# A change to a kernel

A Trainium2 kernel in raw Bass. Each change is traced through the code before it is run; then its result is given, and at the end why.

## The inputs

From the reference program:

~~~python
kernel_name = 'mk_adaln_attn_ffn_d1_seqx_r8_4dcc5e'
~~~

The reference program's inputs, by name, type and shape:

~~~text
x: float32 [2, 512, 128]
cond_1024: float32 [2, 128]
L0_cond_Wx: float32 [128, 512]
L0_cond_Wh: float32 [128, 512]
L0_cond_b: float32 [512]
L0_attn_W_qkv: float32 [128, 384]
L0_attn_b_qkv: float32 [384]
L0_attn_ln_w: float32 [128]
L0_attn_ln_b: float32 [128]
L0_cond2_W_z: float32 [128, 128]
L0_cond2_U_z: float32 [128, 128]
L0_cond2_C_z: float32 [128, 128]
L0_cond2_b_z: float32 [128]
L0_cond2_W_r: float32 [128, 128]
L0_cond2_U_r: float32 [128, 128]
L0_cond2_C_r: float32 [128, 128]
L0_cond2_b_r: float32 [128]
L0_cond2_W: float32 [128, 128]
L0_cond2_U: float32 [128, 128]
L0_cond2_C: float32 [128, 128]
L0_cond2_b: float32 [128]
L0_ffn_gate: float32 [128, 8]
L0_ffn_W1: float32 [8, 128, 256]
L0_ffn_b1: float32 [8, 256]
L0_ffn_W2: float32 [8, 256, 128]
L0_ffn_b2: float32 [8, 128]
~~~

## The kernel

This version passes the check below. Parts that the changes do not touch are left out, as marked.

~~~python
from contextlib import ExitStack
import concourse.bass as bass
from concourse import mybir
F32 = mybir.dt.float32
BF16 = mybir.dt.bfloat16
FP16 = mybir.dt.float16
ALU = mybir.AluOpType
ACT = mybir.ActivationFunctionType
AX = mybir.AxisListType
D = 128
SPAN = 32
LN_EPS = 1e-5
NE, HID = 8, 256
EULER = 2.718281828459045
HSCALE = 4096.0
PARTS_W, PARTS_H = 3, 2
PROD_FIRST = [(2, 0), (1, 0), (0, 0)]
PROD_SECOND = [(1, 1), (0, 1)]
PROD_X = [(2, 0), (1, 1), (0, 2), (1, 0), (0, 1), (0, 0)]
def adaln_kernel(nc: bass.Bass, t_in, out: bass.AP):
    B, T, _ = t_in["x"].shape
    C = SPAN
    NCH = T // C
    SEG = 2 * C
    NSEG = T // SEG
    LAG = 12
    FIRST = C + LAG
    R = C * B
    TOK = T * B
    NT = TOK // 128
    TILE = 128 // B
    KH = HID // 128
    HALF = 512
    assert TILE == SEG and KH == 2
    LH = 0
    GH = LH + 4 * D
    QKV = GH + 3 * D
    NSTATE = QKV + 3 * D
    LX = NSTATE
    GX = LX + 4 * D
    NW = GX + 3 * D
    SCORE_SCALE = 1.0 / float(D * SPAN) ** 0.5
    with ExitStack() as ctx:
        def sb(name, shape, dt=F32):
            return ctx.enter_context(nc.sbuf_tensor(name, shape, dt))
        def pb(name, shape=(128, 512)):
            return ctx.enter_context(nc.psum_tensor(name, list(shape), F32))
        def sem(name):
            return ctx.enter_context(nc.semaphore(name))
        wall = sb("wall", [128, NW])
        wrest = sb("wrest", [128, NW])
        wparts = sb("wparts", [128, PARTS_W, NW], BF16)
        cw = sb("cw", [128, 3 * D])
        condT = sb("condT", [128, B])
        xrows = sb("xrows", [R, NCH, D])
        xrest = sb("xrest", [128, TOK])
        xTparts = sb("xTparts", [128, 3, TOK + R], BF16)
        xchunk = sb("xchunk", [128, 3, R], BF16)
        ident = sb("ident", [128, 128])
        lnw = sb("lnw", [R, D])
        lnb = sb("lnb", [R, D])
        bqk = sb("bqk", [128, 2])
        bv = sb("bv", [2 * R, D])
        bias_in = sb("bias_in", [B, 7 * D])
        bias_sum = sb("bias_sum", [B, 7 * D])
        bias_rest = sb("bias_rest", [B, 7 * D])
        bias_p = sb("bias_p", [B, 7 * D], BF16)
        bias_rows = sb("bias_rows", [128, 7 * D], BF16)
        onehot = sb("onehot", [128, C, B], BF16)
        batch_rows = sb("batch_rows", [B, C * 2, B])
        mask = sb("mask", [128, R])
        neghalf = sb("neghalf", [R, 1])
        lstm_h = [sb(f"lstm_h{p}", [128, SEG + 1, B, 3], FP16) for p in range(PARTS_H)]
        l_gates = sb("l_gates", [128, 3, B, 3])
        l_g = sb("l_g", [128, B, 3])
        l_c = sb("l_c", [128, B, 3])
        g_mul = sb("g_mul", [128, B, 4])
        g_add = sb("g_add", [128, B, 4])
        gru_h1 = sb("gru_h1", [128, B, 4], FP16)
        gru_hf = sb("gru_hf", [128, SEG + 1, B, 4])
        gru_h2 = sb("gru_h2", [128, B], FP16)
        g_zc = sb("g_zc", [128, B])
        g_rh1 = sb("g_rh1", [128, B, 4], FP16)
        g_rh2 = sb("g_rh2", [128, B, 4], FP16)
        qT = sb("qT", [128, R])
        kT = sb("kT", [128, 2 * R])
        vrows = sb("vrows", [2 * R, D])
        sT = sb("sT", [2 * R, R])
        stats = sb("stats", [R, 6])
        aggr = sb("aggr", [R, 2])
        var_eps = sb("var_eps", [R, 1])
        rstd = sb("rstd", [R, 1])
        centred = sb("centred", [R, D])
        xln = sb("xln", [R, D])
        x2rows = sb("x2rows", [R, D])
        x2parts = [sb(f"x2parts{p}", [128, R], BF16) for p in range(3)]
        x2rest = sb("x2rest", [128, R])
        gathered = sb("gathered", [128, TILE, B])
        tile_h = sb("tile_h", [128, 128])
        gate_w = sb("gate_w", [128, NE])
        w1 = sb("w1", [128, NE, HID])
        w2 = sb("w2", [128, NE, KH, D])
        b1 = sb("b1", [128, NE, KH])
        b2 = sb("b2", [NE, D])
        logits = sb("logits", [128, NE])
# ... lines 106 to 131 left out
        def expert_banks(last):
            return (p_lstm[0], p_lstm[1]) if last else (p_a, p_b)
        tail_banks = p_lstm + p_r
        tail_out_banks = p_zc
# ... lines 136 to 139 left out
        SMALL = 8
# ... lines 141 to 160 left out
        def seg_sem(name):
            seg_sems.append(sem(name))
            return seg_sems[-1]
        lstm_h1_ready = seg_sem("lstm_h1_ready")
        lstm_h2_ready = seg_sem("lstm_h2_ready")
        lstm_pre_ready = seg_sem("lstm_pre_ready")
        lstm_sig_ready = seg_sem("lstm_sig_ready")
        lstm_g_ready = seg_sem("lstm_g_ready")
        lstm_fc_ready = seg_sem("lstm_fc_ready")
        lstm_c_ready = seg_sem("lstm_c_ready")
        lstm_tc_ready = seg_sem("lstm_tc_ready")
        gru_h1_ready = seg_sem("gru_h1_ready")
        gru_hf_ready = seg_sem("gru_hf_ready")
        gru_h2_ready = seg_sem("gru_h2_ready")
        gru_r_pre_ready = seg_sem("gru_r_pre_ready")
        gru_z_pre_ready = seg_sem("gru_z_pre_ready")
        gru_c_pre_ready = seg_sem("gru_c_pre_ready")
        gru_r_ready = seg_sem("gru_r_ready")
        gru_z_ready = seg_sem("gru_z_ready")
        gru_zc_ready = seg_sem("gru_zc_ready")
        gru_rh1_ready = seg_sem("gru_rh1_ready")
        gru_rh2_ready = seg_sem("gru_rh2_ready")
        gru_t_ready = seg_sem("gru_t_ready")
        xchunk_ready = seg_sem("xchunk_ready")
        xln_ready = seg_sem("xln_ready")
        q_pre_ready = seg_sem("q_pre_ready")
        k_pre_ready = seg_sem("k_pre_ready")
        v_pre_ready = seg_sem("v_pre_ready")
        q_ready = seg_sem("q_ready")
        k_ready = seg_sem("k_ready")
        v_ready = seg_sem("v_ready")
        s_pre_ready = seg_sem("s_pre_ready")
        s_ready = seg_sem("s_ready")
        o_ready = seg_sem("o_ready")
        ln_step = seg_sem("ln_step")
        var_ready = seg_sem("var_ready")
        rstd_ready = seg_sem("rstd_ready")
        x2_ready = seg_sem("x2_ready")
        x2T_ready = seg_sem("x2T_ready")
        x2_split = seg_sem("x2_split")
        x2p_ready = seg_sem("x2p_ready")
        keys_moved = seg_sem("keys_moved")
        values_moved = seg_sem("values_moved")
        lstm_in_used = seg_sem("lstm_in_used")
# ... lines 205 to 231 left out
        def w(part, col):
            return wparts[:, part, col:col + D]
        def seg_end(eng, n):
            eng.drain().then_inc(seg_done, 1)
            eng.wait_ge(seg_go, n + 1)
            eng.sem_inc(seg_entered, 1)
        def lstm_place(i):
            return i // C, i % C
        def gru_place(i):
            t = i - C - LAG + SEG
            return t // C % 2, t % C
        def before(i):
            return i if i else SEG
        def attentions(first, last):
            return [(C, 0)] if first else [(0, -1)] if last else [(0, -1), (C, 0)]
        def gru_steps(first, last):
            return range(FIRST, SEG) if first else range(C + LAG) if last else range(SEG)
        def expert_work(first, last):
            if first:
                return {}
            work = [("gates", 0, 0), ("bias", 0, 0)]
            for e in range(NE):
                work += [("hidden", e, j) for j in range(KH)] + [("out", e, j) for j in range(KH)]
            if last:
                steps = range(1, C + LAG)
            else:
                steps = list(range(LAG, C)) + [C + LAG] + list(range(C + LAG + 2, SEG))
            return dict(zip(steps, work))
        LOGITS = C + LAG + 1
        GATE_STEPS = {i: j for j, i in enumerate([LOGITS + 1, LOGITS + 2, LOGITS + 3] + list(range(LOGITS + 5, LOGITS + 16)))}
        @block.sync
        def _(sp):
            def load(dst, src, s):
                sp.dma_start(dst, src).then_inc(s, 16)
# ... lines 266 to 278 left out
            def end_segment(n):
                sp.wait_ge(seg_done, 4 * (n + 1))
                sp.sem_inc(seg_clearing, 1)
                sp.sem_clear(range(seg_sems[0].num, seg_sems[-1].num + 1))
                sp.drain().then_inc(seg_go, 1)
            def save_x2(n, first, last):
                for k, (_, c) in enumerate(attentions(first, last)):
                    sp.wait_ge(x2_ready, k + 1)
                    half = c % 2 * R
                    sp.dma_start(x2all[half:half + R, bass.ds(n + 1 + c, 1), :].rearrange("r n d -> r (n d)"),
                                 x2rows[:, :]).then_inc(x2_saved, 16)
            def slot(n):
                return x2all[:, bass.ds(n - 1, 1), :].rearrange("r n d -> r (n d)")
# ... lines 292 to 302 left out
            def store(lo, hi):
                for b in range(B):
                    sp.dma_start(out[b, lo * TILE:hi * TILE, :].rearrange("(k t) d -> t k d", t=TILE),
                                 x2all[b:128:B, lo + 1:hi + 1, :]).then_inc(stored, 16)
# ... lines 307 to 313 left out
        def _(pool):
# ... lines 315 to 327 left out
            pool.memset(vrows[0:R, :], 0.0)
            pool.memset(neghalf[:, :], -0.5)
            for x in lstm_h:
                pool.memset(x[:, :, :, :], 0.0)
            pool.memset(gru_h1[:, :, :], 0.0)
            pool.memset(gru_h2[:, :], 0.0)
            pool.memset(g_rh1[:, :, :], 0.0)
            pool.memset(gru_hf[:, FIRST, :, :], 0.0)
            pool.memset(xTparts[:, :, TOK:], 0.0)
            pool.memset(gathered[:, :, :], 0.0)
            pool.memset(x2all[:, 0, :], 0.0)
            pool.memset(gates[:, :], 0.0)
            pool.memset(euler[:, :], EULER)
            pool.memset(l_gates[:, :, :, :], 0.0)
            pool.memset(l_c[:, :, :], 0.0)
            pool.memset(l_g[:, :, :], 0.0)
            pool.memset(g_mul[:, :, :], 0.0)
            pool.memset(g_add[:, :, :], 0.0).then_inc(pool_step, 1)
            pool.wait_ge(pool_step, 7)
            pool.memset(lstm_h[0][:, :, :, 0], -HSCALE)
            pool.memset(g_rh1[:, :, 1], -1.0)
            pool.memset(g_add[:, :, 1], HSCALE).then_inc(consts_ready, 1)
            pool.wait_ge(consts_ready, 1)
            pool.wait_ge(mask_same, 1)
            pool.affine_select(out=mask[0:R, :], in_=mask[0:R, :], compare_op=ALU.is_gt, fill=0.0, base=0,
                               pattern=[[-1, R]], channel_multiplier=1).then_inc(mask_ready, 1)
            pool.affine_select(out=mask[R:2 * R, :], in_=mask[R:2 * R, :], compare_op=ALU.is_ge, fill=0.0, base=0,
                               pattern=[[1, R]], channel_multiplier=-1).then_inc(mask_ready, 1)
            def segment(n, first, last):
                atts = attentions(first, last)
                def residual(k):
                    if k:
                        pool.wait_ge(x2_ready, k)
                    pool.tensor_tensor(xln[:, :], xrows[:, bass.ds(2 * n + atts[k][1], 1), :].rearrange("r n d -> r (n d)"),
                                       lnb[:, :], ALU.add).then_inc(xln_ready, 1)
                    pool.wait_ge(xln_ready, k + 1)
                def next_inputs(k):
                    if k:
                        pool.wait_ge(lstm_in_used, k)
                    pool.tensor_copy(xchunk[:, :, :], xTparts[:, :, bass.ds((2 * n + 1 + k) * R, R)]).then_inc(xchunk_ready, 1)
                def inv_std(k):
                    pool.wait_ge(var_ready, k + 1)
                    pool.tensor_tensor(rstd[:, :], var_eps[:, :], neghalf[:, :], ALU.pow).then_inc(rstd_ready, 1)
                    pool.wait_ge(rstd_ready, k + 1)
                def gather(lo, hi, step):
                    pool.tensor_copy(gathered[:, step:step + hi - lo, :], gru_hf[:, lo + 1:hi + 1, :, 3]).then_inc(gathering, 1)
                if not first:
                    pool.tensor_copy(tile_h[:, :], gathered[:, :, :].rearrange("p t b -> p (t b)")).then_inc(tile_moved, 1)
                    pool.wait_ge(tile_moved, 1)
                    gather(FIRST, SEG, 0)
                if not last:
                    next_inputs(0)
# ... lines 380 to 382 left out
                inv_std(0)
                if not first and not last:
                    next_inputs(1)
                if not first:
                    pool.wait_ge(gru_hf_ready, C)
                    gather(0, C, SEG - FIRST)
                    if not last:
                        residual(1)
                        inv_std(1)
                    pool.wait_ge(gru_hf_ready, C + LAG)
                    gather(C, C + LAG, SEG - LAG)
                if not first and not last:
                    pool.wait_ge(gate_step, 3)
                    pool.tensor_tensor(exps[:, :], euler[:, :], expo[:, :], ALU.pow).then_inc(exps_ready, 1)
# ... lines 397 to 410 left out
        def _(act):
# ... lines 412 to 418 left out
            def small(dst, src):
                act.dma_start(dst, src).then_inc(small_in, 16)
                return 1
# ... lines 422 to 431 left out
            def query(k):
                act.wait_ge(q_pre_ready, k)
                act.activation(qT[:, :], p_a[:, 0:R], ACT.Identity, bias=bqk[:, 0:1]).then_inc(q_ready, 1)
            def move_keys(k):
                act.wait_ge(s_pre_ready, k)
                act.activation(kT[:, 0:R], kT[:, R:2 * R], ACT.Copy).then_inc(keys_moved, 1)
            def move_values(k):
                act.wait_ge(o_ready, k)
                act.activation(vrows[0:R, :], vrows[R:2 * R, :], ACT.Copy).then_inc(values_moved, 1)
            side = {1: query, 4: move_keys, 5: move_values}
            def relu(e, j, last):
                act.wait_ge(hid_pre, KH * e + j + 1)
                act.activation(hidden[:, j, :], expert_banks(last)[0][:, 0:128], ACT.Relu, bias=b1[:, e, j:j + 1],
                               scale=1.0 / HSCALE).then_inc(hid_ready, 1)
            def segment(n, first, last):
# ... lines 447 to 449 left out
                for i in range(C + LAG if last else SEG):
# ... lines 451 to 456 left out
                    if i in steps:
                        s = i - steps[0] + 1
                        c, t = gru_place(i)
                        act.wait_ge(gru_r_pre_ready, s)
                        act.activation(gru_hf[:, before(i), :, 2], r_pre[c][:, t, :], ACT.Sigmoid).then_inc(gru_r_ready, 1)
                        act.wait_ge(gru_z_pre_ready, s)
                        act.activation(g_zc[:, :], zc_pre[c][:, t, 0, :], ACT.Sigmoid, scale=-1.0).then_inc(gru_zc_ready, 1)
                        act.activation(g_mul[:, :, 2], zc_pre[c][:, t, 0, :], ACT.Sigmoid).then_inc(gru_z_ready, 1)
                    if not last:
                        c, t = lstm_place(i)
# ... lines 467 to 469 left out
                        act.activation(l_g[:, :, 1], p_lstm[c][:, j + 3 * B:j + 4 * B], ACT.Tanh).then_inc(lstm_g_ready, 1)
                    if i in steps:
                        c, t = gru_place(i)
                        act.wait_ge(gru_c_pre_ready, s)
                        act.activation(g_mul[:, :, 3], zc_pre[c][:, t, 1, :], ACT.Tanh).then_inc(gru_t_ready, 1)
                    if not last:
                        act.wait_ge(lstm_c_ready, i + 1)
# ... lines 477 to 491 left out
        def _(dve):
            def link(ins, n=[0]):
                n[0] += 1
                ins.then_inc(dve_step, 1)
                dve.wait_ge(dve_step, n[0])
            def split3(parts, src, rest, scale=None):
                if scale is None:
                    link(dve.tensor_copy(parts[0], src))
                    link(dve.tensor_tensor(rest, src, parts[0], ALU.subtract))
                else:
                    link(dve.tensor_scalar(parts[0], src, scale, None, ALU.mult))
                    link(dve.scalar_tensor_tensor(out=rest, in0=src, scalar=scale, in1=parts[0],
                                                  op0=ALU.mult, op1=ALU.subtract))
                link(dve.tensor_copy(parts[1], rest))
                return dve.tensor_tensor(parts[2], rest, parts[1], ALU.subtract)
            def split_w(lo, hi, scale=None):
                return split3([wparts[:, p, lo:hi] for p in range(3)], wall[:, lo:hi], wrest[:, lo:hi], scale)
            link(dve.memset(bias_rows[:, :], 0.0))
            link(dve.memset(top[:, :], -1.0))
            dve.wait_ge(lstm_w_in, 32)
            split_w(LX, LX + 4 * D).then_inc(lstm_w_ready, 1)
            for h in range(TOK // HALF):
                dve.wait_ge(xT_pre, (h + 1) * (HALF // R))
                ins = split3([xTparts[:, p, h * HALF:(h + 1) * HALF] for p in range(3)], xT_bank[h][:, :],
                             xrest[:, h * HALF:(h + 1) * HALF])
                link(ins)
            link(dve.tensor_copy(xchunk[:, :, :], xTparts[:, :, 0:R]))
            dve.sem_inc(xT_ready, 1)
            split_w(LH, LH + 4 * D, 1.0 / HSCALE).then_inc(lstm_w_ready, 1)
            dve.wait_ge(small_in, 16 * SMALL)
            dve.wait_ge(vz_pre, 1)
            link(dve.tensor_copy(bias_sum[:, 0:4 * D], bias_in[:, 0:4 * D]))
            link(dve.tensor_tensor(bias_sum[:, 4 * D:7 * D], p_vz[0:B, 0:3 * D], bias_in[:, 4 * D:7 * D], ALU.add))
            link(dve.tensor_copy(bias_p[:, :], bias_sum[:, :]))
            link(dve.tensor_copy(bias_rows[0:B, :], bias_p[:, :]))
            link(dve.tensor_tensor(bias_rest[:, :], bias_sum[:, :], bias_p[:, :], ALU.subtract))
            link(dve.tensor_copy(bias_p[:, :], bias_rest[:, :]))
            link(dve.tensor_copy(bias_rows[32:32 + B, :], bias_p[:, :]))
            dve.tensor_tensor(bias_rows[64:64 + B, :], bias_rest[:, :], bias_p[:, :], ALU.subtract).then_inc(bias_ready, 1)
            dve.wait_ge(same_pre, 1)
            dve.tensor_scalar(mask[:, :], p_same[:, 0:R], SCORE_SCALE, None, ALU.mult).then_inc(mask_same, 1)
            dve.wait_ge(rest_w_in, 16 * 7)
            link(split_w(GH, NSTATE, 1.0 / HSCALE))
            split_w(GX, NW).then_inc(rest_w_ready, 1)
            dve.wait_ge(consts_ready, 1)
            dve.wait_ge(mask_ready, 2)
            def scan(out_, mul, op, other):
                def flat(x):
                    return x.rearrange("p b k -> p (b k)")
                return dve.tensor_tensor_scan(flat(out_), flat(mul), flat(other), 0.0, ALU.mult, op)
            def gru_gates(i, s):
                was = gru_hf[:, before(i), :, :]
                dve.wait_ge(gru_r_ready, s)
                dve.tensor_tensor(g_rh1[:, :, 3], was[:, :, 2], was[:, :, 3], ALU.mult).then_inc(gru_rh1_ready, 1)
                dve.wait_ge(gru_zc_ready, s)
                dve.tensor_tensor(g_add[:, :, 3], g_zc[:, :], was[:, :, 3], ALU.mult)
                dve.wait_ge(gru_rh1_ready, s)
                scan(g_rh2[:, :, :], was, ALU.subtract, g_rh1[:, :, :]).then_inc(gru_rh2_ready, 1)
            def gru_state(i, s, kept):
                if kept and i == FIRST:
                    dve.wait_ge(gathering, 1)
                dve.wait_ge(gru_t_ready, s)
                scan(gru_h1[:, :, :], g_mul[:, :, :], ALU.add, g_add[:, :, :]).then_inc(gru_h1_ready, 1)
                scan(gru_hf[:, i + 1, :, :], g_mul[:, :, :], ALU.add, g_add[:, :, :]).then_inc(gru_hf_ready, 1)
                dve.wait_ge(gru_hf_ready, s)
                dve.tensor_tensor(gru_h2[:, :], gru_hf[:, i + 1, :, 3], gru_h1[:, :, 3], ALU.subtract).then_inc(gru_h2_ready, 1)
            def lstm_cell(i):
                dve.wait_ge(lstm_sig_ready, i + 1)
                dve.tensor_tensor(l_gates[:, 0, :, 1], l_gates[:, 1, :, 0], l_c[:, :, 1], ALU.mult).then_inc(lstm_fc_ready, 1)
                dve.wait_ge(lstm_fc_ready, i + 1)
                dve.wait_ge(lstm_g_ready, i + 1)
                scan(l_c[:, :, :], l_g[:, :, :], ALU.add, l_gates[:, 0, :, :]).then_inc(lstm_c_ready, 1)
            l_out = l_gates[:, :, :, :].rearrange("p g b k -> p (g b k)")[:, 2 * 3 * B - 1:3 * 3 * B - 1]
            def lstm_state(i):
                dve.wait_ge(lstm_tc_ready, i + 1)
                dve.scalar_tensor_tensor(out=lstm_h[0][:, i + 1, :, 2], in0=l_gates[:, 2, :, 0], scalar=HSCALE,
                                         in1=l_gates[:, 2, :, 1], op0=ALU.mult, op1=ALU.mult).then_inc(lstm_h1_ready, 1)
                dve.wait_ge(lstm_h1_ready, i + 1)
                dve.tensor_tensor_scan(lstm_h[1][:, i + 1, :, :].rearrange("p b k -> p (b k)"), l_out,
                                       lstm_h[0][:, i + 1, :, :].rearrange("p b k -> p (b k)"), 0.0,
                                       ALU.mult, ALU.subtract).then_inc(lstm_h2_ready, 1)
            def keys(k, saved):
                if k > 1:
                    dve.wait_ge(keys_moved, k - 1)
                dve.wait_ge(k_pre_ready, k)
                dve.tensor_scalar(kT[:, R:2 * R], p_b[:, 0:R], bqk[:, 1:2], None, ALU.add).then_inc(k_ready, 1)
            def values(k, saved):
                if k > 1:
                    dve.wait_ge(values_moved, k - 1)
                dve.wait_ge(v_pre_ready, k)
                dve.tensor_tensor(vrows[R:2 * R, :], p_a[R:2 * R, 0:D], bv[R:2 * R, :], ALU.add).then_inc(v_ready, 1)
            def masked_scores(k, saved):
                dve.wait_ge(s_pre_ready, k)
                dve.tensor_tensor(sT[:, :], p_b[:, 0:R], mask[:, :], ALU.mult).then_inc(s_ready, 1)
            def ln_stats(k, saved):
                dve.wait_ge(o_ready, k)
                dve.bn_stats(stats[:, :], p_b[0:R, 0:D]).then_inc(ln_step, 1)
            def ln_variance(k, saved):
                dve.wait_ge(ln_step, 3 * k - 2)
                dve.bn_aggr(aggr[:, :], stats[:, :]).then_inc(ln_step, 1)
            def ln_centre(k, saved):
                dve.wait_ge(ln_step, 3 * k - 1)
                dve.tensor_scalar(var_eps[:, :], aggr[:, 1:2], LN_EPS, None, ALU.add).then_inc(var_ready, 1)
                dve.scalar_tensor_tensor(out=centred[:, :], in0=p_b[0:R, 0:D], scalar=aggr[:, 0:1], in1=lnw[:, :],
                                         op0=ALU.subtract, op1=ALU.mult).then_inc(ln_step, 1)
            def residual(k, saved):
                dve.wait_ge(ln_step, 3 * k)
                dve.wait_ge(rstd_ready, k)
                dve.wait_ge(xln_ready, k)
                if saved is not None:
                    dve.wait_ge(x2_saved, saved)
                dve.scalar_tensor_tensor(out=x2rows[:, :], in0=centred[:, :], scalar=rstd[:, 0:1], in1=xln[:, :],
                                         op0=ALU.mult, op1=ALU.add).then_inc(x2_ready, 1)
            def split_a(k, saved):
                dve.wait_ge(x2T_ready, k)
                dve.tensor_copy(x2parts[0][:, :], p_a[:, 0:R]).then_inc(x2p_ready, 1)
            def split_b(k, saved):
                dve.wait_ge(x2p_ready, 3 * k - 2)
                dve.tensor_tensor(x2rest[:, :], p_a[:, 0:R], x2parts[0][:, :], ALU.subtract).then_inc(x2_split, 1)
            def split_c(k, saved):
                dve.wait_ge(x2_split, k)
                dve.tensor_copy(x2parts[1][:, :], x2rest[:, :]).then_inc(x2p_ready, 1)
            def split_d(k, saved):
                dve.wait_ge(x2p_ready, 3 * k - 1)
                dve.tensor_tensor(x2parts[2][:, :], x2rest[:, :], x2parts[1][:, :], ALU.subtract).then_inc(x2p_ready, 1)
            side = {1: [keys], 2: [values], 3: [masked_scores], 4: [ln_stats], 5: [ln_variance], 6: [ln_centre],
                    7: [residual], 8: [split_a], 9: [split_b, split_c], 10: [split_d]}
            def gate_operations(bank):
                return [
                    lambda: dve.tensor_copy(logits[:, :], bank[:, 0:NE]),
                    lambda: dve.max(largest[:, :], logits[:, :]),
                    lambda: dve.tensor_scalar(expo[:, :], logits[:, :], largest[:, 0:1], 1.0 / HSCALE,
                                              ALU.subtract, ALU.mult),
                    lambda: dve.tensor_reduce(row_sum[:, :], exps[:, :], AX.X, ALU.add),
                    lambda: dve.reciprocal(row_inv[:, :], row_sum[:, :]),
                    lambda: dve.tensor_scalar(probs[:, :], exps[:, :], row_inv[:, 0:1], None, ALU.mult),
                    lambda: dve.max(largest[:, :], probs[:, :]),
                    lambda: dve.tensor_copy(top[:, 0:2], largest[:, 0:2]),
                    lambda: dve.match_replace(struck[:, :], top[:, :], probs[:, :], -2.0),
                    lambda: dve.scalar_tensor_tensor(out=chosen[:, :], in0=struck[:, :], scalar=0.0, in1=probs[:, :],
                                                     op0=ALU.is_lt, op1=ALU.mult),
                    lambda: dve.tensor_reduce(row_sum[:, :], chosen[:, :], AX.X, ALU.add),
                    lambda: dve.tensor_scalar(row_sum[:, :], row_sum[:, :], 1e-12, None, ALU.max),
                    lambda: dve.reciprocal(row_inv[:, :], row_sum[:, :]),
                    lambda: dve.tensor_scalar(gates[:, :], chosen[:, :], row_inv[:, 0:1], None, ALU.mult),
                ]
            gate_ops = gate_operations(p_a)
            def next_gates(j):
                if j == 0:
                    dve.wait_ge(logits_ready, 1)
                elif j == 3:
                    dve.wait_ge(exps_ready, 1)
                else:
                    dve.wait_ge(gate_step, j)
                gate_ops[j]().then_inc(gate_step, 1)
            def expert_sums(what, e, j, last):
                bank_h, bank_e = expert_banks(last)
                total = x2all[:, NT - 1, :] if last else acc[:, :]
                if what == "gates":
                    dve.wait_ge(gT_pre, 1)
                    dve.tensor_copy(gates_T[:, :], bank_h[0:NE, 0:128]).then_inc(gT_ready, 1)
                elif what == "bias":
                    dve.wait_ge(eo_pre, 1)
                    if last:
                        dve.wait_ge(x2_saved, 16 * (NCH - 1))
                    else:
                        dve.wait_ge(acc_in, 16)
                    dve.tensor_tensor(total, bank_e[:, 0:D], total, ALU.add).then_inc(acc_ready, 1)
                elif what == "out" and j == KH - 1:
                    dve.wait_ge(eo_pre, e + 2)
                    dve.wait_ge(acc_ready, e + 1)
                    dve.scalar_tensor_tensor(out=total, in0=bank_e[:, 0:D], scalar=gates[:, e:e + 1], in1=total,
                                             op0=ALU.mult, op1=ALU.add).then_inc(acc_ready, 1)
            def segment(n, first, last):
                steps = gru_steps(first, last)
                atts = attentions(first, last)
                kept = not first
                work = expert_work(first, last)
                for i in range(C + LAG if last else SEG):
                    for k, (a, c) in enumerate(atts):
                        for piece in side.get(i - a, []):
                            piece(k + 1, None if first else 16 * (2 * n + c))
                    if i - 1 in work:
                        expert_sums(*work[i - 1], last)
                    if not first and not last and i in GATE_STEPS:
                        next_gates(GATE_STEPS[i])
                    if i in steps:
                        gru_gates(i, i - steps[0] + 1)
                    if not last:
                        lstm_cell(i)
                    if i in steps:
                        gru_state(i, i - steps[0] + 1, kept)
                    if not last:
                        lstm_state(i)
                if not last:
                    seg_end(dve, n)
            segment(0, True, False)
            with dve.Fori(1, NSEG) as n:
                segment(n, False, False)
            segment(NSEG, False, True)
            dve.wait_ge(tail_logits_ready, 1)
            for j, operation in enumerate(gate_operations(tail_out_banks[1])):
                if j == 3:
                    dve.wait_ge(tail_exps_ready, 1)
                elif j:
                    dve.wait_ge(tail_gate_step, j)
                operation().then_inc(tail_gate_step, 1)
            dve.wait_ge(tail_gT_pre, 1)
            dve.tensor_copy(gates_T[:, :], p_a[0:NE, 0:128]).then_inc(tail_gT_ready, 1)
            dve.wait_ge(x2_saved, 16 * NCH)
            dve.wait_ge(tail_eo_pre, 1)
            last_tile = x2all[:, NT, :]
            dve.tensor_tensor(last_tile, p_b[:, 0:D], last_tile, ALU.add).then_inc(tail_acc_ready, 1)
            for e in range(NE):
                dve.wait_ge(tail_eo_pre, e + 2)
                dve.wait_ge(tail_acc_ready, e + 1)
                dve.scalar_tensor_tensor(out=last_tile, in0=tail_out_banks[e % 2][:, 0:D], scalar=gates[:, e:e + 1],
                                         in1=last_tile, op0=ALU.mult, op1=ALU.add).then_inc(tail_acc_ready, 1)
        @block.tensor
        def _(pe):
            def mm(out_, lhsT, rhs, start=False):
                return pe.matmul(out_, lhsT, rhs, start=start, stop=True, skip_group_check=True)
            def by_step(x):
                return x.rearrange("p (t b) -> p t b", b=B)
            def lstm_from_x(c, g):
                mm(lstm_pre[c][:, :, g, :], bias_rows[:, g * D:(g + 1) * D], onehot[:, :, :], start=(g == 0))
                for a, b in PROD_X:
                    ins = mm(lstm_pre[c][:, :, g, :], w(a, LX + g * D), by_step(xchunk[:, b, :]))
                return ins
            def gru_outs(c):
                return [r_pre[c], zc_pre[c][:, :, 0, :], zc_pre[c][:, :, 1, :]]
            pe.wait_ge(ident_ready, 1)
# ... lines 724 to 727 left out
            pe.wait_ge(cond_in, 16 * 4)
            mm(p_vz[0:B, 0:3 * D], condT[:, :], cw[:, :], start=True).then_inc(vz_pre, 1)
            pe.wait_ge(batch_rows_ready, 1)
            batches = batch_rows[:, :, :].rearrange("p t b -> p (t b)")
            mm(p_same[:, 0:R], batches, batches[:, 0:R], start=True).then_inc(same_pre, 1)
            pe.wait_ge(bias_ready, 1)
            pe.wait_ge(consts_ready, 1)
            pe.wait_ge(lstm_w_ready, 2)
            pe.wait_ge(xT_ready, 1)
            for g in range(4):
                lstm_from_x(0, g)
            for g in range(4):
                ins = mm(lstm_pre[0][:, 0, g, :], wall[:, LH + g * D:LH + (g + 1) * D], condT[:, :])
            ins.then_inc(first_pre, 1)
            pe.wait_ge(rest_w_ready, 1)
            def lstm_products(i, pairs):
                c, t = lstm_place(i)
                for g in range(4):
                    for a, b in pairs:
                        ins = mm(lstm_pre[c][:, t, g, :], w(a, LH + g * D), lstm_h[b][:, before(i), :, 2])
                return ins
            def gru_products(i, g, pairs):
                c, t = gru_place(i)
                h = [gru_h1[:, :, 3], gru_h2[:, :]] if g < 2 else [g_rh1[:, :, 3], g_rh2[:, :, 3]]
                for a, b in pairs:
                    ins = mm(gru_outs(c)[g][:, t, :], w(a, GH + g * D), h[b])
                return ins
            pairs = PROD_FIRST + PROD_SECOND
            def states(c):
                lo = 1 if c == 0 else 1 + C
                return [lstm_h[p][:, lo:lo + C, :, 2].rearrange("p t b -> p (t b)") for p in range(PARTS_H)]
            def queries_keys(k, c):
                if k == 2:
                    pe.wait_ge(hid_ready, sum(1 for i, x in expert_work(False, False).items() if i < C and x[0] == "hidden"))
                    pe.wait_ge(acc_ready, 1 + sum(1 for i, x in expert_work(False, False).items()
                                                  if i < C and x[0] == "out" and x[2] == KH - 1))
                for j, (out_, done) in enumerate(((p_a, q_pre_ready), (p_b, k_pre_ready))):
                    for m, (a, b) in enumerate(pairs):
                        ins = mm(out_[:, 0:R], w(a, QKV + j * D), states(c)[b], start=(m == 0))
                    ins.then_inc(done, 1)
            def values(k, c):
                pe.wait_ge(q_ready, k)
                for m, (a, b) in enumerate(pairs):
                    ins = mm(p_a[R:2 * R, 0:D], states(c)[b], w(a, QKV + 2 * D), start=(m == 0))
                ins.then_inc(v_pre_ready, 1)
            def scores(k, c):
                pe.wait_ge(k_ready, k)
                mm(p_b[:, 0:R], kT[:, :], qT[:, :], start=True).then_inc(s_pre_ready, 1)
            def output(k, c):
                pe.wait_ge(s_ready, k)
                pe.wait_ge(v_ready, k)
                mm(p_b[0:R, 0:D], sT[:, :], vrows[:, :], start=True).then_inc(o_ready, 1)
            def columns(k, c):
                pe.wait_ge(x2_ready, k)
                pe.transpose(p_a[:, 0:R], x2rows[:, :], ident[0:R, 0:R]).then_inc(x2T_ready, 1)
            def gru_from_x(part):
                def piece(k, c):
                    outs = gru_outs(c % 2)
                    if part == 0:
                        for g in range(3):
                            mm(outs[g], bias_rows[:, (4 + g) * D:(5 + g) * D], onehot[:, :, :], start=(g < 2))
                    pe.wait_ge(x2p_ready, 3 * (k - 1) + part + 1)
                    for g in range(3):
                        for a in range(3 - part):
                            mm(outs[g], w(a, GX + g * D), by_step(x2parts[part][:, :]))
                return piece
            side = {0: queries_keys, 1: values, 2: scores, 3: output, 7: columns, 8: gru_from_x(0), 9: gru_from_x(1),
                    10: gru_from_x(2)}
            AHEAD = [4, 5, 6, 11]
            def experts(what, e, j, last, logits_before):
# ... lines 798 to 800 left out
                elif what == "bias":
                    pe.wait_ge(gT_ready, 1)
                    mm(bank_e[:, 0:D], gates_T[:, :], b2[:, :], start=True).then_inc(eo_pre, 1)
                elif what == "hidden":
                    if e or j:
                        pe.wait_ge(hid_ready, KH * e + j)
                    else:
                        pe.wait_ge(tile_moved, 1)
                    if logits_before:
                        pe.wait_ge(gate_step, 1)
                    mm(bank_h[:, 0:128], w1[:, e, j * 128:(j + 1) * 128], tile_h[:, :], start=True).then_inc(hid_pre, 1)
                elif what == "out":
                    if j == 0:
                        pe.wait_ge(hid_ready, KH * (e + 1))
                        pe.wait_ge(acc_ready, e + 1)
                    ins = mm(bank_e[:, 0:D], hidden[:, j, :], w2[:, e, j, :], start=(j == 0))
                    if j == KH - 1:
                        ins.then_inc(eo_pre, 1)
            def segment(n, first, last):
                steps = gru_steps(first, last)
                atts = attentions(first, last)
                work = expert_work(first, last)
                for i in range(C + LAG if last else SEG):
                    s = i - steps[0]
                    if i in steps:
                        if s:
                            pe.wait_ge(gru_h1_ready, s)
                        gru_products(i, 0, PROD_FIRST)
                        gru_products(i, 1, PROD_FIRST)
                        if s:
                            pe.wait_ge(gru_h2_ready, s)
                        gru_products(i, 0, PROD_SECOND).then_inc(gru_r_pre_ready, 1)
                        gru_products(i, 1, PROD_SECOND).then_inc(gru_z_pre_ready, 1)
                    if not last:
                        if i:
                            pe.wait_ge(lstm_h1_ready, i)
                        lstm_products(i, PROD_FIRST)
                        if i:
                            pe.wait_ge(lstm_h2_ready, i)
                        lstm_products(i, PROD_SECOND).then_inc(lstm_pre_ready, 1)
                    if i in steps:
                        pe.wait_ge(gru_rh1_ready, s + 1)
                        pe.wait_ge(gru_z_ready, s + 1)
                        gru_products(i, 2, PROD_FIRST)
                        pe.wait_ge(gru_rh2_ready, s + 1)
                        gru_products(i, 2, PROD_SECOND).then_inc(gru_c_pre_ready, 1)
                    for k, (a, c) in enumerate(atts):
                        if i - a in side:
                            side[i - a](k + 1, c)
                    if i in work:
                        experts(*work[i], last, not last and i > LOGITS)
                    if not first and not last and i == LOGITS:
                        pe.wait_ge(gathering, 3)
                        mm(p_a[:, 0:NE], gathered[:, :, :].rearrange("p t b -> p (t b)"), gate_w[:, :],
                           start=True).then_inc(logits_ready, 1)
                    if not last and i % C in AHEAD:
                        k, g = i // C + 1, AHEAD.index(i % C)
                        pe.wait_ge(xchunk_ready, k)
                        ins = lstm_from_x(k % 2, g)
                        if g == 3:
                            ins.then_inc(lstm_in_used, 1)
                if not last:
                    seg_end(pe, n)
# ... lines 864 to 869 left out
            def tail_rows(i):
                if i >= 4:
                    pe.wait_ge(tail_hid_ready, i - 3)
                mm(tail_banks[i % 4][:, 0:128], w1[:, i // KH, i % KH * 128:(i % KH + 1) * 128], rows,
                   start=True).then_inc(tail_hid_pre, 1)
            pe.wait_ge(gathering, 3)
            mm(tail_out_banks[1][:, 0:NE], rows, gate_w[:, :], start=True).then_inc(tail_logits_ready, 1)
            for i in range(KH * NE):
                tail_rows(i)
            pe.wait_ge(tail_gate_step, 14)
            pe.transpose(p_a[0:NE, 0:128], gates[:, :], ident[:, :]).then_inc(tail_gT_pre, 1)
            pe.wait_ge(tail_gT_ready, 1)
            mm(p_b[:, 0:D], gates_T[:, :], b2[:, :], start=True).then_inc(tail_eo_pre, 1)
            for e in range(NE):
                pe.wait_ge(tail_hid_ready, KH * (e + 1))
                if e >= 2:
                    pe.wait_ge(tail_acc_ready, e)
                for j in range(KH):
                    ins = mm(tail_out_banks[e % 2][:, 0:D], tail_hidden[:, e, j, :], w2[:, e, j, :], start=(j == 0))
                ins.then_inc(tail_eo_pre, 1)
_INS = ["x", "cond_1024", "L0_cond_Wx", "L0_cond_Wh", "L0_cond_b", "L0_attn_W_qkv", "L0_attn_b_qkv",
        "L0_attn_ln_w", "L0_attn_ln_b", "L0_cond2_W_z", "L0_cond2_U_z", "L0_cond2_C_z", "L0_cond2_b_z",
        "L0_cond2_W_r", "L0_cond2_U_r", "L0_cond2_C_r", "L0_cond2_b_r", "L0_cond2_W", "L0_cond2_U",
        "L0_cond2_C", "L0_cond2_b", "L0_ffn_gate", "L0_ffn_W1", "L0_ffn_b1", "L0_ffn_W2", "L0_ffn_b2"]
def kernel(**inputs):
# ... lines 895 to 900 left out
    for name in _INS:
        a = _np.ascontiguousarray(inputs[name])
        arrays[f"in_{name}"] = a
        t_in[name] = nc.dram_tensor(f"in_{name}", a.shape, _mybir.dt.from_np(a.dtype), kind="ExternalInput").ap()
    out = nc.dram_tensor("out_0", inputs["x"].shape, _mybir.dt.float32, kind="ExternalOutput").ap()
# ... lines 906 to 909 left out
~~~

## The check

Each version is built for the chip and then run in the instruction-level simulator with its race detector on. The run must end, and the outputs must be finite and agree with the reference within bounds. A version can fail by a data race, a semaphore race, a deadlock, NaN or inf, wrong values, a read of memory that it has not written, or a refusal by the build. The simulator fills memory that was never written with NaN and refuses most reads of bytes that still belong to an earlier tile. The race detector takes semaphore waits and drains, with what follows from them, as order. Queue order serves between TensorE's matmuls and transposes, except in the row-tile case below; on another engine it does not order a compute instruction's write after an earlier compute instruction's read, whatever the distance. It also counts as data races, when nothing orders them, two engines on one PSUM bank and 32-partition quadrant, reads included; two matmuls from different row tiles of one tiling mode into one bank and quadrant; and two Pool instructions in which different Q7 cores both read or both write the same 16 partitions, the cores being counted from each operand's start partition. A wait on an engine's compute instruction covers its earlier compute instructions. Most reads of SBUF or PSUM bytes last written under another tensor's name are refused, padding included.

## Change 1, to the kernel above

~~~diff
--- before.py
+++ after.py
@@ -13,6 +13,7 @@
 NE, HID = 8, 256
 EULER = 2.718281828459045
 HSCALE = 4096.0
+GRID = 1.5 * 2.0 ** 24
 PARTS_W, PARTS_H = 3, 2
 PROD_FIRST = [(2, 0), (1, 0), (0, 0)]
 PROD_SECOND = [(1, 1), (0, 1)]
@@ -74,14 +75,15 @@
         l_gates = sb("l_gates", [128, 3, B, 3])
         l_g = sb("l_g", [128, B, 3])
         l_c = sb("l_c", [128, B, 3])
-        g_mul = sb("g_mul", [128, B, 4])
-        g_add = sb("g_add", [128, B, 4])
-        gru_h1 = sb("gru_h1", [128, B, 4], FP16)
-        gru_hf = sb("gru_hf", [128, SEG + 1, B, 4])
+        g_mul = sb("g_mul", [128, B, 6])
+        g_add = sb("g_add", [128, B, 6])
+        gru_h1 = sb("gru_h1", [128, B, 6], FP16)
+        gru_hf = sb("gru_hf", [128, SEG + 1, B, 6])
         gru_h2 = sb("gru_h2", [128, B], FP16)
+        wneg = sb("wneg", [128, 2, 2 * D], BF16)
         g_zc = sb("g_zc", [128, B])
-        g_rh1 = sb("g_rh1", [128, B, 4], FP16)
-        g_rh2 = sb("g_rh2", [128, B, 4], FP16)
+        g_rh1 = sb("g_rh1", [128, B, 6], FP16)
+        g_rh2 = sb("g_rh2", [128, B, 6], FP16)
         qT = sb("qT", [128, R])
         kT = sb("kT", [128, 2 * R])
         vrows = sb("vrows", [2 * R, D])
@@ -180,6 +182,7 @@
         gru_zc_ready = seg_sem("gru_zc_ready")
         gru_rh1_ready = seg_sem("gru_rh1_ready")
         gru_rh2_ready = seg_sem("gru_rh2_ready")
+        gru_kept_ready = seg_sem("gru_kept_ready")
         gru_t_ready = seg_sem("gru_t_ready")
         xchunk_ready = seg_sem("xchunk_ready")
         xln_ready = seg_sem("xln_ready")
@@ -346,6 +349,9 @@
             pool.wait_ge(pool_step, 7)
             pool.memset(lstm_h[0][:, :, :, 0], -HSCALE)
             pool.memset(g_rh1[:, :, 1], -1.0)
+            pool.memset(g_mul[:, :, 4:6], 1.0)
+            pool.memset(g_add[:, :, 4], GRID)
+            pool.memset(g_add[:, :, 5], -GRID)
             pool.memset(g_add[:, :, 1], HSCALE).then_inc(consts_ready, 1)
             pool.wait_ge(consts_ready, 1)
             pool.wait_ge(mask_same, 1)
@@ -532,6 +538,7 @@
             dve.tensor_scalar(mask[:, :], p_same[:, 0:R], SCORE_SCALE, None, ALU.mult).then_inc(mask_same, 1)
             dve.wait_ge(rest_w_in, 16 * 7)
             link(split_w(GH, NSTATE, 1.0 / HSCALE))
+            dve.tensor_scalar(wneg[:, :, :], wparts[:, 0:2, GH:GH + 2 * D], -1.0, None, ALU.mult)
             split_w(GX, NW).then_inc(rest_w_ready, 1)
             dve.wait_ge(consts_ready, 1)
             dve.wait_ge(mask_ready, 2)
@@ -543,18 +550,22 @@
                 was = gru_hf[:, before(i), :, :]
                 dve.wait_ge(gru_r_ready, s)
                 dve.tensor_tensor(g_rh1[:, :, 3], was[:, :, 2], was[:, :, 3], ALU.mult).then_inc(gru_rh1_ready, 1)
-                dve.wait_ge(gru_zc_ready, s)
-                dve.tensor_tensor(g_add[:, :, 3], g_zc[:, :], was[:, :, 3], ALU.mult)
                 dve.wait_ge(gru_rh1_ready, s)
                 scan(g_rh2[:, :, :], was, ALU.subtract, g_rh1[:, :, :]).then_inc(gru_rh2_ready, 1)
-            def gru_state(i, s, kept):
+                dve.wait_ge(gru_zc_ready, s)
+                dve.tensor_tensor(g_add[:, :, 3], g_zc[:, :], was[:, :, 3], ALU.mult).then_inc(gru_kept_ready, 1)
+            def gru_state(i, s, kept, last):
                 if kept and i == FIRST:
                     dve.wait_ge(gathering, 1)
+                now = gru_hf[:, i + 1, :, :]
                 dve.wait_ge(gru_t_ready, s)
+                if last:
+                    dve.wait_ge(gru_kept_ready, s)
+                scan(now, g_mul[:, :, :], ALU.add, g_add[:, :, :]).then_inc(gru_hf_ready, 1)
                 scan(gru_h1[:, :, :], g_mul[:, :, :], ALU.add, g_add[:, :, :]).then_inc(gru_h1_ready, 1)
-                scan(gru_hf[:, i + 1, :, :], g_mul[:, :, :], ALU.add, g_add[:, :, :]).then_inc(gru_hf_ready, 1)
                 dve.wait_ge(gru_hf_ready, s)
-                dve.tensor_tensor(gru_h2[:, :], gru_hf[:, i + 1, :, 3], gru_h1[:, :, 3], ALU.subtract).then_inc(gru_h2_ready, 1)
+                dve.scalar_tensor_tensor(out=gru_h2[:, :], in0=now[:, :, 4], scalar=GRID, in1=now[:, :, 3],
+                                         op0=ALU.subtract, op1=ALU.subtract).then_inc(gru_h2_ready, 1)
             def lstm_cell(i):
                 dve.wait_ge(lstm_sig_ready, i + 1)
                 dve.tensor_tensor(l_gates[:, 0, :, 1], l_gates[:, 1, :, 0], l_c[:, :, 1], ALU.mult).then_inc(lstm_fc_ready, 1)
@@ -680,7 +691,7 @@
                     if not last:
                         lstm_cell(i)
                     if i in steps:
-                        gru_state(i, i - steps[0] + 1, kept)
+                        gru_state(i, i - steps[0] + 1, kept, last)
                     if not last:
                         lstm_state(i)
                 if not last:
@@ -748,9 +759,10 @@
                 return ins
             def gru_products(i, g, pairs):
                 c, t = gru_place(i)
-                h = [gru_h1[:, :, 3], gru_h2[:, :]] if g < 2 else [g_rh1[:, :, 3], g_rh2[:, :, 3]]
+                h = [gru_h1[:, :, 5], gru_h2[:, :]] if g < 2 else [g_rh1[:, :, 3], g_rh2[:, :, 3]]
                 for a, b in pairs:
-                    ins = mm(gru_outs(c)[g][:, t, :], w(a, GH + g * D), h[b])
+                    weight = wneg[:, a, g * D:(g + 1) * D] if g < 2 and b == 1 else w(a, GH + g * D)
+                    ins = mm(gru_outs(c)[g][:, t, :], weight, h[b])
                 return ins
             pairs = PROD_FIRST + PROD_SECOND
             def states(c):
@@ -826,11 +838,10 @@
                         if s:
                             pe.wait_ge(gru_h1_ready, s)
                         gru_products(i, 0, PROD_FIRST)
-                        gru_products(i, 1, PROD_FIRST)
                         if s:
                             pe.wait_ge(gru_h2_ready, s)
                         gru_products(i, 0, PROD_SECOND).then_inc(gru_r_pre_ready, 1)
-                        gru_products(i, 1, PROD_SECOND).then_inc(gru_z_pre_ready, 1)
+                        gru_products(i, 1, PROD_FIRST + PROD_SECOND).then_inc(gru_z_pre_ready, 1)
                     if not last:
                         if i:
                             pe.wait_ge(lstm_h1_ready, i)
~~~

### Trace

1. The hunks in order.
 - `GRID = 1.5 * 2.0 ** 24` is a new constant, 25165824.
 - `g_mul`, `g_add`, `gru_h1`, `gru_hf`, `g_rh1` and `g_rh2` go from 4 to 6 columns per batch. `wneg` [128, 2, 256] BF16 is new.
 - `gru_kept_ready` joins the cleared semaphore range.
 - Pool sets `g_mul` columns 4 and 5 to 1, `g_add` column 4 to GRID and column 5 to -GRID.
 - VectorE writes `wneg` from `wparts[:, 0:2, GH:GH + 2 * D]`.
 - `gru_gates` writes `g_add[:, :, 3]` after the `g_rh2` scan, with an increment.
 - `gru_state` scans `gru_hf` first and `gru_h1` second; `gru_h2` comes from columns 4 and 3 of `now`. A wait on `gru_kept_ready` exists only for `last`.
 - PE reads `gru_h1[:, :, 5]`, and `wneg` for second parts of gates r and z. All z products move after the `gru_h2_ready` wait.

2. Sizes. TILE = 128 // B equals SEG = 64, so B = 2 and R = 64. `gru_hf` grows by 65·2·2·4 = 1040 bytes, `wneg` takes 1024, and the rest is tens of bytes. The total cannot be formed from the printed lines; the growth is small.

3. Constants. Are the new memsets ordered? They follow `pool.wait_ge(pool_step, 7)`, which covers the full memsets of `g_mul` and `g_add`, and precede the memset that increments `consts_ready`. VectorE waits on `consts_ready`, and a wait covers Pool's earlier instructions. All start at partition 0, so each core keeps its own partitions.

4. `wneg`. It reads the GH columns after `link(split_w(GH, ...))`, whose wait has passed. Source and destination are both [128, 2, 256], and negating bf16 is exact. Its write carries no increment, but `split_w(GX, NW).then_inc(rest_w_ready, 1)` follows on VectorE, and PE does `pe.wait_ge(rest_w_ready, 1)` before any GRU product. PROD_SECOND uses a = 1 and 0, inside the two parts. Written before read.

5. Arithmetic of the state scan, per batch: column 0 gives 0; column 1 gives 4096; column 2 gives z·4096; column 3 gives H = z·4096·t + kept; column 4 gives H + GRID; column 5 subtracts GRID. GRID lies in [2^24, 2^25), where fp32 steps by 2, so column 5 is H rounded to a multiple of 2. For |H| up to 4096 that is exact in fp16. `gru_h2` is (column 4 - GRID) - H, the negative of the remainder, and `wneg` restores the sign. The remainder is at most 1, which fp16 holds to about 2^-12, small beside 4096. The values PE reads are right.

6. Is `g_add[:, :, 3]` finished before the scan reads it? Formerly the write sat ahead of the rh2 scan, so `gru_rh2_ready` covered it through PE and ACT. Now it does not. In segments that are not last, `lstm_cell(i)` runs between: its `lstm_fc_ready` increment is on a VectorE instruction after the `g_add` write, and `dve.wait_ge(lstm_fc_ready, i + 1)` covers earlier VectorE work. In the last segment there is no `lstm_cell`, and `dve.wait_ge(gru_kept_ready, s)` does it; s runs 1 to 44, one increment each. Ordered in both cases.

7. Writes after reads. At step s+1 `g_add` is rewritten after `gru_r_ready`, which follows PE's wait on `gru_h1_ready` and `gru_h2_ready` at s; the h1 scan, the last reader of `g_add` and `g_mul`, is then done. ACT rewrites `g_zc` and `g_mul` after `gru_z_pre_ready`, behind the same PE waits, so the moved `g_zc` read is covered too. PE reads `gru_h1` and `gru_h2` before its c products; the next writes follow `gru_t_ready`, which follows `gru_c_pre_ready`. ACT's column 2 write to `gru_hf` follows `gru_r_pre_ready`, behind `gru_h2_ready`, after the hf scan. No unordered pair here.

8. `now` is read by `gru_h2` after `dve.wait_ge(gru_hf_ready, s)`. The first `was`, slot FIRST = 44, is memset over all six columns. A later i = 0 uses slot 64, written at i = 63 in the previous segment. The scan fills all six, so nothing is unwritten. Pool's gathers take column 3 only, and the `gathering` wait remains before the scan at i = FIRST.

9. Deadlock? PE r products, ACT r, VectorE rh1 and rh2; PE z products need only h1 and h2; ACT zc; VectorE kept. PE's c products wait on rh1, z and rh2, none of which needs c. No cycle. `gru_kept_ready` is cleared after the four engines' drains; an unwaited increment there is harmless.

10. What do the two new columns put in the fp16 outputs? `gru_h1` is [128, B, 6] FP16, and `scan(gru_h1[:, :, :], g_mul[:, :, :], ALU.add, g_add[:, :, :])` writes every column. At i = 44, s = 1, column 4 is about 25165824 + H, with |H| ≤ 4096. The largest finite fp16 is 65504. The conversion overflows to inf in all 128 partitions and both batches, on the first GRU step and every later one.

11. The same in `g_rh2`. Its scan multiplies by `was`, now six wide. At i = 45: column 0 gives 0, column 1 gives 1, column 2 gives r, column 3 the remainder d of r·H. Column 4 gives (GRID + H)·d - 0. Any |d| above 0.0026 overflows fp16, and d reaches 0.25 near H = 1000. Column 5 multiplies once more by column 5 of `was`, about 10^9 or more. At i = 44 `was` is zero there, so this begins at the second step.

12. Do those infs reach an output? The next batch starts with multiplier 0. With the running value in fp32, as VectorE computes, 0 times a finite 10^9 is 0; only the stored elements are infinite. PE reads column 5 of `gru_h1` and column 3 of `g_rh2`, never column 4. So the output would stay finite. The infinities are nevertheless written by instructions in the run; the Trainium skill does not say that an overflowing fp16 write saturates.

13. Weighing. Ordering, initialization, semaphore counts and the algebra of the rounded split all close. The certain irregularity on every schedule is the h1 scan storing GRID-sized values in an FP16 tile, at the first GRU step, ahead of the `g_rh2` overflow. The values are dead, so a pass remains possible if only read values and outputs are judged; then the riskiest new access is the `g_add` read, closed by `dve.wait_ge(lstm_fc_ready, i + 1)` or the `last` wait. Since inf arising on the way counts as a failure, the forecast is that the run will stop on a non-finite value in `gru_h1`.

Verdict before the run: it produces NaN or inf (chance of passing: 36 in 100).

### Result

The version passed the check.

## Why change 1 passed

A near version failed with a data race:

~~~text
RaceCondition: Single-core race (core 0)
READ(g_add) without proper synchronization with prior op WRITE(g_add) which is DVE instruction #5244, but this READ is only synchronized with DVE instructions through #5243.
Prior Instruction I-4297 : DVE TensorTensor wait:S[gru_zc_ready]>=1 out=[dt.float32@g_add_set+3:[[12, 128], [6, 2]]] in=[dt.float32@g_zc_set:[[2, 128], [1, 2]], dt.float32@gru_hf_set+771:[[780, 128], [6, 2]]] op=AluOpType.mult  update:S[gru_kept_ready]++1
[cut]
~~~

From that version to this one:

~~~diff
--- before.py
+++ after.py
@@ -555,9 +555,11 @@
                 dve.wait_ge(gru_zc_ready, s)
                 dve.tensor_tensor(g_add[:, :, 3], g_zc[:, :], was[:, :, 3], ALU.mult).then_inc(gru_kept_ready, 1)
-            def gru_state(i, s, kept):
+            def gru_state(i, s, kept, last):
                 if kept and i == FIRST:
                     dve.wait_ge(gathering, 1)
                 now = gru_hf[:, i + 1, :, :]
                 dve.wait_ge(gru_t_ready, s)
+                if last:
+                    dve.wait_ge(gru_kept_ready, s)
                 scan(now, g_mul[:, :, :], ALU.add, g_add[:, :, :]).then_inc(gru_hf_ready, 1)
                 scan(gru_h1[:, :, :], g_mul[:, :, :], ALU.add, g_add[:, :, :]).then_inc(gru_h1_ready, 1)
@@ -690,5 +692,5 @@
                         lstm_cell(i)
                     if i in steps:
-                        gru_state(i, i - steps[0] + 1, kept)
+                        gru_state(i, i - steps[0] + 1, kept, last)
                     if not last:
                         lstm_state(i)
~~~

The place most easily broken is `g_add[:, :, 3]`. Its write moved behind the `g_rh2` scan, so PE's wait on `gru_rh2_ready`, and through it `gru_t_ready`, no longer covers it.

In segments that are not last, `lstm_cell(i)` stands between: `dve.wait_ge(lstm_fc_ready, i + 1)` waits on a later VectorE compute instruction, and a wait on an engine's compute instruction covers its earlier compute instructions. In the last segment `lstm_cell` is skipped, and only `if last: dve.wait_ge(gru_kept_ready, s)` orders the write before `scan(now, ...)`.

The near version lacks that wait. Its message names the `g_add` write at offset 3, which increments `gru_kept_ready`, and a later READ of `g_add` synchronized only through DVE #5243, one short of #5244. The message does not print the reader. The repair adds a wait in the last segment alone, so the race lay there, and the first instruction there to read `g_add` after the write is `scan(now, ...)`.

The deciding rule is in the check, and the Trainium skill's VectorE page agrees: the DRAIN does not make a same-engine read after write safe.

The GRID-sized values in `gru_h1` column 4 did not fail the run. PE reads only column 5, and the scan's running value stays fp32.

On a chip. No chip run of this version is shown, and a pass in the simulator leaves that open.

The trace in hindsight. Step 13 went wrong: "Since inf arising on the way counts as a failure". It let dead FP16 columns decide, although step 12 had shown that PE reads `gru_h1[:, :, 5]` and `g_rh2[:, :, 3]`, never column 4. With step 10 it assumed without checking that an overflowing FP16 store becomes inf and that an unread one stops the run; no printed rule or skill page states either. What the store leaves in column 4 is not shown by this run. The outputs' finiteness followed from the printed reads and the fp32 scan.

Step 6 had closed the real risk with the right two lines and the count of 44 steps.

Step 5's rounding holds: column 4 is already rounded to a multiple of 2, so column 5 is an exact subtraction. Step 11's "column 2 gives r" holds, since column 1 of the scan leaves 1, and so does its 0.0026 threshold (65504 / 25165824).

To carry over. When a VectorE write moves behind the instruction whose semaphore covered it, find the covering wait in every segment variant, the last one included. Judge an FP16 overflow in a scan's spare columns by which columns are read afterwards.
